# A change to a kernel

A Trainium2 kernel in Tile for eight cores. Each change is traced through the code before it is run; then its result is given, and at the end why.

## The reference

~~~python
import numpy as np
import jax
import jax.numpy as jnp
def _softmax(x, axis=-1):
    return jax.nn.softmax(x, axis=axis)
def _gelu(x):
    return jax.nn.gelu(x, approximate=True)
def _silu(x):
    return jax.nn.silu(x)
def _sigmoid(x):
    return jax.nn.sigmoid(x)
def _layernorm(x, axis=-1, eps=1e-05):
    m = jnp.mean(x, axis=axis, keepdims=True)
    v = jnp.var(x, axis=axis, keepdims=True)
    return (x - m) / jnp.sqrt(v + eps)
def _scatter_add(tgt, idx, src, axis=0):
    return tgt.at[idx].add(src)
def _segment_sum(src, seg, n):
    return jax.ops.segment_sum(src, seg, n)
kernel_name = 'mk_seq_preln_d1_jaxref_r8_30cbd6'
def setup_float32(seed: int=0):
    np.random.seed(seed)
    _w = jnp.asarray
    def _L0_attn_setup():
        import jax, jax.numpy as jnp
        import numpy as np
        DIM = 128
        B, N = (8, 512)
        EPS = 1e-06
        key = jax.random.key(0)
        k1, k2, k3, k4 = jax.random.split(key, 4)
        x = jax.random.normal(k1, (B, N, DIM), dtype=jnp.float32)
        s = 1.0 / np.sqrt(DIM)
        W_qkv = jax.random.uniform(k2, (3 * DIM, DIM), jnp.float32, -s, s)
        W_out = jax.random.uniform(k3, (DIM, DIM), jnp.float32, -s, s)
        b_out = jax.random.uniform(k4, (DIM,), jnp.float32, -s, s)
        return {'x': x, 'W_qkv': W_qkv, 'W_out': W_out, 'b_out': b_out}
    _L0_attn_in = _L0_attn_setup()
    def _L0_ffn_setup():
        import math
        import jax, jax.numpy as jnp
        from jax import lax
        import numpy as np
        E = 16
        K = 2
        CF = 1.25
        key = jax.random.key(0)
        k0, k1, k2, k3, k4 = jax.random.split(key, 5)
        B, S, D, H = (2, 256, 128, 128)
        scale = 0.02
        return {'x': jax.random.normal(k0, (B, S, D), dtype=jnp.float32), 'router_w': jax.random.normal(k1, (D, E), dtype=jnp.float32) * scale, 'gate_w': jax.random.normal(k2, (E, D, H), dtype=jnp.float32) * scale, 'up_w': jax.random.normal(k3, (E, D, H), dtype=jnp.float32) * scale, 'down_w': jax.random.normal(k4, (E, H, D), dtype=jnp.float32) * scale}
    _L0_ffn_in = _L0_ffn_setup()
    _d = {'L0_attn_x': _L0_attn_in['x'], 'L0_attn_W_qkv': _L0_attn_in['W_qkv'], 'L0_attn_W_out': _L0_attn_in['W_out'], 'L0_attn_b_out': _L0_attn_in['b_out'], 'L0_ffn_router_w': _L0_ffn_in['router_w'], 'L0_ffn_gate_w': _L0_ffn_in['gate_w'], 'L0_ffn_up_w': _L0_ffn_in['up_w'], 'L0_ffn_down_w': _L0_ffn_in['down_w']}
    _x0 = _d['L0_attn_x']
    _d['L0_attn_x'] = jax.random.normal(jax.random.fold_in(jax.random.key(0), 1), (16, 256, 128), dtype=_x0.dtype)
    del _x0
    return _d
def reference_float32(L0_attn_x, L0_attn_W_qkv, L0_attn_W_out, L0_attn_b_out, L0_ffn_router_w, L0_ffn_gate_w, L0_ffn_up_w, L0_ffn_down_w):
    def _L0_attn_ref(x, W_qkv, W_out, b_out):
        import jax, jax.numpy as jnp
        import numpy as np
        DIM = 128
        B, N = (8, 512)
        EPS = 1e-06
        qkv = jnp.einsum('bnd,ed->bne', x, W_qkv)
        q, k, v = jnp.split(qkv, 3, axis=-1)
        q = jax.nn.relu(q) + EPS
        k = jax.nn.relu(k) + EPS
        kv = jnp.einsum('bnd,bne->bde', k, v)
        z = 1.0 / (jnp.einsum('bnd,bd->bn', q, k.sum(axis=1)) + EPS)
        attn = jnp.einsum('bnd,bde,bn->bne', q, kv, z)
        return jnp.einsum('bne,fe->bnf', attn, W_out) + b_out
    def _L0_ffn_ref(x, router_w, gate_w, up_w, down_w):
        import math
        import jax, jax.numpy as jnp
        from jax import lax
        import numpy as np
        E = 16
        K = 2
        CF = 1.25
        B, S, D = x.shape
        xf = x.reshape(-1, D)
        T = B * S
        capacity = max(1, math.ceil(T * K / E * CF))
        Cbuf = K * capacity
        logits = xf @ router_w
        probs = jax.nn.softmax(logits, axis=-1)
        w, idx = lax.top_k(probs, K)
        oh = jax.nn.one_hot(idx, E, dtype=w.dtype)
        rank = jnp.cumsum(oh, axis=0) - oh
        myrank = jnp.sum(rank * oh, axis=-1)
        keep = myrank < capacity
        w = jnp.where(keep, w, 0.0)
        flat_e = idx.reshape(-1)
        flat_w = w.reshape(-1)
        keep_f = keep.reshape(-1)
        tok = jnp.repeat(jnp.arange(T, dtype=jnp.int32), K)
        ohk = jax.nn.one_hot(flat_e, E, dtype=jnp.int32) * keep_f[:, None].astype(jnp.int32)
        pos = jnp.cumsum(ohk, axis=0) - ohk
        slot = jnp.sum(pos * ohk, axis=-1)
        e_idx = jnp.where(keep_f, flat_e, E)
        dispatch = jnp.full((E + 1, Cbuf), T, dtype=jnp.int32).at[e_idx, slot].set(tok)
        wbuf = jnp.zeros((E + 1, Cbuf), dtype=w.dtype).at[e_idx, slot].set(flat_w)
        dispatch = dispatch[:E]
        wbuf = wbuf[:E]
        x_pad = jnp.concatenate([xf, jnp.zeros((1, D), xf.dtype)], axis=0)
        xe = x_pad[dispatch]
        gate = jnp.einsum('ecd,edh->ech', xe, gate_w)
        up = jnp.einsum('ecd,edh->ech', xe, up_w)
        hidden = jax.nn.silu(gate) * up
        out = jnp.einsum('ech,ehd->ecd', hidden, down_w)
        out = out * wbuf[:, :, None]
        combined = jnp.zeros((T + 1, D), dtype=xf.dtype).at[dispatch.reshape(-1)].add(out.reshape(-1, D))
        return combined[:T].reshape(B, S, D)
    x = L0_attn_x
    x = x + _L0_attn_ref(_layernorm(x, axis=-1), L0_attn_W_qkv, L0_attn_W_out, L0_attn_b_out)
    x = x + _L0_ffn_ref(_layernorm(x, axis=-1), L0_ffn_router_w, L0_ffn_gate_w, L0_ffn_up_w, L0_ffn_down_w)
    return x
_drawn_inputs = setup_float32
def setup_float32(seed=0):
    import zlib
    import numpy as np
    out = dict(_drawn_inputs(seed))
    spreads = {}
    factors = {'L0_ffn_router_w': 8.0, 'L0_ffn_gate_w': 8.0, 'L0_ffn_up_w': 8.0, 'L0_ffn_down_w': 8.0}
    for name, (base, spread) in spreads.items():
        noise = np.random.default_rng([zlib.crc32(name.encode()), seed]).standard_normal(out[name].shape)
        drawn = base * np.exp(spread * noise) if base else spread * noise
        out[name] = jnp.asarray(drawn.astype(out[name].dtype))
    for name, factor in factors.items():
        out[name] = (out[name] * factor).astype(out[name].dtype)
    return out
def setup_inputs():
    return {k: jnp.asarray(v).astype(jnp.bfloat16) for k, v in setup_float32(0).items()}
def reference(**inputs):
    out = reference_float32(**{k: v.astype(jnp.float32) for k, v in inputs.items()})
    return jax.tree.map(lambda v: v.astype(jnp.bfloat16), out)
~~~

## The kernel

This version passes the check below.

~~~python
import struct
import concourse.bass as bass
import concourse.tile as tile
from concourse import mybir
from concourse.libnrt import CoreAddress, get_dma_mask_from_physical
from concourse.replica_groups import logical_to_physical_core_id
F32 = mybir.dt.float32
BF16 = mybir.dt.bfloat16
AF = mybir.ActivationFunctionType
OP = mybir.AluOpType
AX = mybir.AxisListType
ET = mybir.EngineType
D = 128
E = 16
CAP = 640.0
EPS_HI = struct.unpack("<f", struct.pack("<I", struct.unpack("<I", struct.pack("<f", 1e-6))[0] & 0xFFFF0000))[0]
ALL = ("core_a", "core_b", "hbm")
def input_shard_spec():
    return {"L0_attn_x": (ALL, None, None)}
def kernel(tc: tile.TileContext, ins: dict, outs: list) -> None:
    nc = tc.nc
    x_d = ins["L0_attn_x"]
    wqkv_d = ins["L0_attn_W_qkv"]
    wout_d = ins["L0_attn_W_out"]
    bout_d = ins["L0_attn_b_out"]
    rw_d = ins["L0_ffn_router_w"]
    gw_d = ins["L0_ffn_gate_w"]
    uw_d = ins["L0_ffn_up_w"]
    dw_d = ins["L0_ffn_down_w"]
    out = outs[0]
    V, S, G, T = nc.vector, nc.scalar, nc.gpsimd, nc.tensor
    with (
        tc.sbuf_pool(name="const", bufs=1) as cp,
        tc.sbuf_pool(name="work", bufs=1) as wp,
        tc.sbuf_pool(name="moe", bufs=3) as mp,
        tc.psum_pool(name="psR", bufs=1) as pr_,
        tc.manual_schedule(engines={ET.PE, ET.Activation, ET.DVE, ET.Pool, ET.SP}),
    ):
        x_sb = wp.tile([128, 2, 2, D], BF16, name="x_sb")
        nc.sync.dma_start(
            out=x_sb[:].rearrange("p b j d -> p b (j d)"),
            in_=x_d[:, :, :].rearrange("b (p j) d -> p b (j d)", j=2),
        )
        wout = cp.tile([128, D], BF16, name="wout")
        S.dma_start(out=wout[:], in_=wout_d[:, :])
        wqkv = cp.tile([128, 3, D], BF16, name="wqkv")
        nc.sync.dma_start(out=wqkv[:], in_=wqkv_d[:, :].rearrange("(c e) d -> e c d", c=3))
        bout = cp.tile([128, D], BF16, name="bout")
        nc.sync.dma_start(out=bout[:], in_=bout_d[:].partition_broadcast(128))
        rw = cp.tile([128, E], BF16, name="rw")
        nc.sync.dma_start(out=rw[:], in_=rw_d[:, :])
        gw = cp.tile([128, E, D], BF16, name="gw")
        uw = cp.tile([128, E, D], BF16, name="uw")
        dw = cp.tile([128, E, D], BF16, name="dw")
        for h in range(2):
            s = slice(8 * h, 8 * h + 8)
            nc.sync.dma_start(out=gw[:, s, :], in_=gw_d[s, :, :].rearrange("e d h -> d e h"))
            nc.sync.dma_start(out=uw[:, s, :], in_=uw_d[s, :, :].rearrange("e d h -> d e h"))
        nc.sync.dma_start(out=dw[:], in_=dw_d[:, :, :].rearrange("e d h -> d e h"))
        S.preload_act_table(AF.Sqrt)
        idb = cp.tile([128, 128], BF16, name="idb")
        eps1 = cp.tile([128, 1], F32, name="eps1")
        ones = cp.tile([128, 128], BF16, name="ones")
        mean_w = cp.tile([128, 128], BF16, name="mean_w")
        tri = cp.tile([128, 2, 128], BF16, name="tri")
        sel = cp.tile([8, 8], F32, name="sel")
        vo = wp.tile([128, 4, 130], BF16, name="vo")
        V.memset(eps1[:], 1e-5)
        onef = cp.tile([1, 128], F32, name="onef")
        V.memset(onef[:], 1.0)
        eps6 = cp.tile([1, 2], BF16, name="eps6")
        V.memset(eps6[:, 0:1], EPS_HI)
        V.memset(eps6[:, 1:2], 1e-6 - EPS_HI)
        V.memset(ones[:], 1.0)
        V.memset(tri[:], 1.0)
        V.memset(mean_w[:], 1.0 / D)
        V.memset(sel[:], 1.0)
        V.memset(vo[:, :, 128:129], 1.0)
        G.affine_select(
            out=idb[:], in_=ones[:], pattern=[[1, 128]], base=0, channel_multiplier=-1,
            compare_op=OP.is_equal, fill=0.0,
        )
        x4 = x_sb[:].rearrange("p b j d -> p (b j) d")
        pa_cm = tc.psum_pool(name="psA", bufs=1)
        pa = pa_cm.__enter__()
        def bank(tag, shape, dt, name):
            return pa.tile(shape, dt, name=name, tag=tag)
        warm = pa.tile([128, 128], F32, name="warm", tag="W")
        def spin(n):
            for _ in range(n):
                T.matmul(warm[:], lhsT=ones[:], rhs=ones[:], start=True, stop=True)
        spin(24)
        def ln_sqrt(mv, rs, b):
            S.activation(out=rs[:, 2 * b:2 * b + 2, :], in_=mv[:, :, 1:2], func=AF.Sqrt, bias=eps1[:])
        def ln_apply(mv, rs, src, dst, b):
            V.reciprocal(out=rs[:, 2 * b:2 * b + 2, :], in_=rs[:, 2 * b:2 * b + 2, :])
            for j in range(2):
                t = 2 * b + j
                V.tensor_scalar(
                    out=dst[:, t, :], in0=src[:, t, :], scalar1=mv[:, j, 0:1], scalar2=rs[:, t, :],
                    op0=OP.subtract, op1=OP.mult,
                )
        B2 = range(2)
        rs1 = wp.tile([128, 4, 1], F32, name="rs1")
        xn = wp.tile([128, 4, D], BF16, name="xn")
        xnT = wp.tile([128, 4, 128], BF16, name="xnT")
        k_sb = wp.tile([128, 4, 128], BF16, name="k_sb")
        qT = wp.tile([128, 512], BF16, name="qT")
        kvw = wp.tile([128, 2, 130], BF16, name="kvw")
        wT_ps = pr_.tile([128, 3, 128], BF16, name="wT_ps", tag="rA")
        wT = cp.tile([128, 4, 128], BF16, name="wT")
        wvo_ps = pa.tile([128, 128], F32, name="wvo_ps", tag="V0")
        def bn(src, st, b):
            for j in range(2):
                V.bn_stats(out=st[:, j, :], in_=src[:, 2 * b + j, :])
        def aggr(st, mv):
            for j in range(2):
                V.bn_aggr(out=mv[:, j, :], in_=st[:, j, :])
        st1 = [wp.tile([128, 2, 6], F32, name=f"st1{b}") for b in B2]
        mv1 = [wp.tile([128, 2, 2], F32, name=f"mv1{b}") for b in B2]
        bn(x4, st1[0], 0)
        aggr(st1[0], mv1[0])
        bn(x4, st1[1], 1)
        T.transpose(wT_ps[:, 2, :], wout[:], idb[:])
        T.transpose(wT_ps[:, 0, :], wqkv[:, 0, :], idb[:])
        T.transpose(wT_ps[:, 1, :], wqkv[:, 1, :], idb[:])
        spin(4)
        ln_sqrt(mv1[0], rs1, 0)
        S.copy(out=wT[:, 3, :], in_=wT_ps[:, 2, :])
        S.copy(out=wT[:, 0:2, :], in_=wT_ps[:, 0:2, :])
        ln_apply(mv1[0], rs1, x4, xn, 0)
        aggr(st1[1], mv1[1])
        T.matmul(wvo_ps[:], lhsT=wqkv[:, 2, :], rhs=wT[:, 3, :], start=True, stop=True)
        ln_sqrt(mv1[1], rs1, 1)
        ln_apply(mv1[1], rs1, x4, xn, 1)
        idf = cp.tile([128, 128], F32, name="idf")
        G.tensor_copy(out=idf[:], in_=idb[:])
        rwf = cp.tile([128, E], F32, name="rwf")
        G.tensor_copy(out=rwf[:], in_=rw[:])
        xb = wp.tile([128, 4, D], F32, name="xb")
        for b in B2:
            G.tensor_tensor(
                out=xb[:, 2 * b:2 * b + 2, :], in0=x4[:, 2 * b:2 * b + 2, :],
                in1=bout[:].unsqueeze(1).broadcast_to([128, 2, D]), op=OP.add,
            )
        for i in range(2):
            G.affine_select(
                out=tri[:, i, :], in_=tri[:, i, :], pattern=[[1, 128]], base=0, channel_multiplier=-1,
                compare_op=OP.is_gt if i == 0 else OP.is_ge, fill=0.0,
            )
        strict, incl = tri[:, 0, :], tri[:, 1, :]
        pid = nc.sync.partition_id()
        G.affine_select(
            out=sel[:], in_=sel[:], pattern=[[1, 8]], base=0, channel_multiplier=-1, compare_op=OP.is_gt, fill=0.0
        )
        selc = cp.tile([8, 1], F32, name="selc")
        nc.sync.dma_start(out=selc[:], in_=sel[:, bass.ds(pid, 1)])
        pert = cp.tile([1, 4, E], F32, name="pert")
        G.iota(pert[:], pattern=[[0, 4], [1, E]], base=0, channel_multiplier=0, allow_small_or_imprecise_dtypes=True)
        G.tensor_scalar(out=pert[:], in0=pert[:], scalar1=-2.0e-6, scalar2=0.0, op0=OP.mult, op1=OP.add)
        every = [wp.tile([128, 8, 2, D], BF16, name=f"every{b}") for b in B2]
        for b in B2:
            G.memset(every[b][:], 0.0)
        cm_ps = pr_.tile([128, E], F32, name="cm_ps", tag="rA")
        rwc = cp.tile([128, E], F32, name="rwc")
        v_ps, num_ps, xnT_ps = [], [], []
        def xn_transpose(b):
            xnT_ps.append(bank(f"X{b}", [128, 2, 128], BF16, f"xnT_ps{b}"))
            for j in range(2):
                T.transpose(xnT_ps[b][:, j, :], xn[:, 2 * b + j, :], idb[:])
        k_ps, q_ps = [], []
        def keys_values(b):
            k_ps.append(bank(f"V{b}", [128, 2, 128], F32, f"k_ps{b}"))
            v_ps.append(bank(f"X{b}", [128, 2, 128], F32, f"v_ps{b}"))
            for j in range(2):
                T.matmul(k_ps[b][:, j, :], lhsT=xnT[:, 2 * b + j, :], rhs=wT[:, 1, :], start=True, stop=True)
            for j in range(2):
                T.matmul(v_ps[b][:, j, :], lhsT=xnT[:, 2 * b + j, :], rhs=wT[:, 2, :], start=True, stop=True)
            V.tensor_scalar(
                out=k_sb[:, 2 * b:2 * b + 2, :], in0=k_ps[b][:], scalar1=0.0, scalar2=1e-6, op0=OP.max, op1=OP.add
            )
        def queries(b):
            q_ps.append(bank(f"Q{b}", [128, 256], F32, f"q_ps{b}"))
            T.matmul(
                q_ps[b][:], lhsT=wT[:, 0, :], rhs=xnT[:, 2 * b:2 * b + 2, :].rearrange("p t c -> p (t c)"),
                start=True, stop=True,
            )
        def relu_q(b):
            V.tensor_scalar(
                out=qT[:, 256 * b:256 * b + 256], in0=q_ps[b][:], scalar1=0.0, scalar2=1e-6, op0=OP.max, op1=OP.add
            )
        def v_evac(b):
            S.copy(out=vo[:, 2 * b:2 * b + 2, 0:128], in_=v_ps[b][:])
        def key_value(b):
            kvw_ps = bank(f"V{b}", [128, 129], F32, f"kvw_ps{b}")
            for j in range(2):
                T.matmul(kvw_ps[:], lhsT=k_sb[:, 2 * b + j, :], rhs=vo[:, 2 * b + j, 0:129], start=(j == 0), stop=(j == 1))
            S.copy(out=kvw[:, b, 0:129], in_=kvw_ps[:])
        def den_eps(b):
            n = bank(f"Q{b}", [128, 2, 256], F32, f"num_ps{b}")
            num_ps.append(n)
            for j in range(2):
                for i in range(2):
                    T.matmul(
                        n[:, j, 128:129], lhsT=ones[0:1, :], rhs=eps6[:, i:i + 1],
                        start=(i == 0 and j == 0), stop=False, skip_group_check=True,
                    )
        def numerator(b):
            for j in range(2):
                t = 2 * b + j
                T.matmul(
                    num_ps[b][:, j, 0:129], lhsT=qT[:, 128 * t:128 * t + 128], rhs=kvw[:, b, 0:129],
                    start=False, stop=True, skip_group_check=True,
                )
        xn_transpose(0)
        S.copy(out=xnT[:, 0:2, :], in_=xnT_ps[0][:])
        S.copy(out=wT[:, 2, :], in_=wvo_ps[:])
        spin(3)
        T.matmul(cm_ps[:], lhsT=mean_w[:], rhs=rw[:], start=True, stop=True)
        keys_values(0)
        queries(0)
        relu_q(0)
        xn_transpose(1)
        v_evac(0)
        S.copy(out=xnT[:, 2:4, :], in_=xnT_ps[1][:])
        spin(2)
        key_value(0)
        keys_values(1)
        den_eps(0)
        numerator(0)
        queries(1)
        x1 = wp.tile([128, 4, D], F32, name="x1")
        z = wp.tile([128, 4, 1], F32, name="z")
        rs2 = wp.tile([128, 4, 1], F32, name="rs2")
        xn2 = wp.tile([128, 4, D], BF16, name="xn2")
        xTf = wp.tile([128, 4, 128], F32, name="xTf")
        xTb = wp.tile([128, 512], BF16, name="xTb")
        lgc = pr_.tile([128, 6, E], F32, name="lgc", tag="rA")
        lg, cnt_ps = lgc[:, 0:4, :], lgc[0:1, 4:6, :].rearrange("p a e -> p (a e)")
        def recip_den(b):
            s = slice(2 * b, 2 * b + 2)
            V.reciprocal(out=z[:, s, :], in_=num_ps[b][:, :, 128:129])
        def x1_transpose(b):
            ps = bank(f"X{b}", [128, 2, 128], F32, f"x1T{b}")
            for j in range(2):
                T.transpose(ps[:, j, :], x1[:, 2 * b + j, :], idf[:])
            return ps
        def logits(b):
            for t in (2 * b, 2 * b + 1):
                T.matmul(
                    lgc[:, t, :], lhsT=xTf[:, t, :], rhs=rwc[:], start=False, stop=True, skip_group_check=True
                )
        def xn2_transpose(b):
            xT = bank(f"Q{b}", [128, 2, 128], BF16, f"xT{b}")
            for j in range(2):
                T.transpose(xT[:, j, :], xn2[:, 2 * b + j, :], idb[:])
            return xT
        def residual1(t):
            V.scalar_tensor_tensor(
                out=x1[:, t, :], in0=num_ps[t // 2][:, t % 2, 0:128], scalar=z[:, t, :], in1=xb[:, t, :],
                op0=OP.mult, op1=OP.add,
            )
        recip_den(0)
        relu_q(1)
        v_evac(1)
        key_value(1)
        den_eps(1)
        spin(4)
        numerator(1)
        residual1(0)
        residual1(1)
        st2 = [wp.tile([128, 2, 6], F32, name=f"st2{b}") for b in B2]
        mv2 = [wp.tile([128, 2, 2], F32, name=f"mv2{b}") for b in B2]
        bn(x1, st2[0], 0)
        recip_den(1)
        aggr(st2[0], mv2[0])
        V.tensor_tensor(out=rwc[:], in0=rwf[:], in1=cm_ps[:], op=OP.subtract)
        ps0 = x1_transpose(0)
        ln_sqrt(mv2[0], rs2, 0)
        residual1(2)
        V.reciprocal(out=rs2[:, 0:2, :], in_=rs2[:, 0:2, :])
        residual1(3)
        bn(x1, st2[1], 1)
        aggr(st2[1], mv2[1])
        S.copy(out=xTf[:, 0:2, :], in_=ps0[:])
        spin(10)
        T.matmul(
            lg, lhsT=onef[:], rhs=pert[:].rearrange("p t e -> p (t e)"), start=True, stop=False, skip_group_check=True
        )
        ps1 = x1_transpose(1)
        G.tensor_scalar(
            out=xn2[:, 0, :], in0=x1[:, 0, :], scalar1=mv2[0][:, 0, 0:1], scalar2=rs2[:, 0, :],
            op0=OP.subtract, op1=OP.mult,
        )
        S.copy(out=xTf[:, 2:4, :], in_=ps1[:])
        logits(0)
        ln_sqrt(mv2[1], rs2, 1)
        V.tensor_scalar(
            out=xn2[:, 1, :], in0=x1[:, 1, :], scalar1=mv2[0][:, 1, 0:1], scalar2=rs2[:, 1, :],
            op0=OP.subtract, op1=OP.mult,
        )
        xT0 = xn2_transpose(0)
        logits(1)
        S.copy(out=xTb[:, 0:256], in_=xT0[:].rearrange("p t c -> p (t c)"))
        S.preload_act_table_set("silu_and_others")
        spin(4)
        ln_apply(mv2[1], rs2, x1, xn2, 1)
        spin(2)
        xT1 = xn2_transpose(1)
        spin(4)
        m8 = wp.tile([128, 4, 8], F32, name="m8")
        for t in range(4):
            V.max(out=m8[:, t, :], in_=lgc[:, t, :])
        V.tensor_copy(out=xTb[:, 256:512], in_=xT1[:].rearrange("p t c -> p (t c)"))
        pa_cm.__exit__(None, None, None)
        with tc.psum_pool(name="psC", bufs=1, reuse_waits="tile") as pc:
            h_all = wp.tile([128, E, 512], BF16, name="h_all")
            hw = wp.tile([128, 4, E, 128], BF16, name="hw")
            WB = wp.tile([128, 4, E, 128], BF16, name="WB")
            y = wp.tile([128, 4, D], BF16, name="y")
            GP, UP, SG, US = {}, {}, {}, {}
            def gate(e):
                GP[e] = pc.tile([128, 512], F32, name=f"g_ps{e}", tag="g", bufs=3)
                T.matmul(GP[e][:], lhsT=gw[:, e, :], rhs=xTb[:], start=True, stop=True)
            def up(e):
                UP[e] = pc.tile([128, 512], F32, name=f"u_ps{e}", tag="u", bufs=4)
                T.matmul(UP[e][:], lhsT=uw[:, e, :], rhs=xTb[:], start=True, stop=True)
            def silu(e):
                SG[e] = mp.tile([128, 512], BF16, name="sg", bufs=6)
                S.activation(out=SG[e][:], in_=GP[e][:], func=AF.Silu)
            def evac(e):
                US[e] = mp.tile([128, 512], BF16, name="us", bufs=4)
                S.copy(out=US[e][:], in_=UP[e][:])
            def mul(eng, e):
                u = US[e] if e in US else UP[e]
                eng.tensor_tensor(out=h_all[:, e, :], in0=u[:], in1=SG[e][:], op=OP.mult)
            def weigh(eng, t, a, b):
                eng.tensor_tensor(
                    out=hw[:, t, a:b, :], in0=h_all[:, a:b, 128 * t:128 * t + 128], in1=WB[:, t, a:b, :], op=OP.mult
                )
            oh = wp.tile([128, 4, 2, E], BF16, name="oh")
            oht = oh[:].rearrange("p t k e -> p t (k e)")
            dl = wp.tile([128, 4, E + 1], F32, name="dl")
            th = wp.tile([128, 4, E + 1], F32, name="th")
            om = wp.tile([128, 4, E + 1], F32, name="om")
            r = wp.tile([128, 4, E + 1], F32, name="r")
            w2 = wp.tile([128, 4, 1], F32, name="w2")
            zn = wp.tile([128, 4, 1], F32, name="zn")
            zs = wp.tile([128, 4, 1], F32, name="zs")
            xz = wp.tile([128, 2, D], F32, name="xz")
            ohe = wp.tile([128, 4, 2, E], F32, name="ohe")
            wk = wp.tile([128, 4, 2, E], F32, name="wk")
            wm = wp.tile([128, 8, 4, 2], BF16, name="wm")
            wr = wp.tile([8, 8, 128], BF16, name="wr")
            cntf = wp.tile([1, 32], F32, name="cntf")
            allc = wp.tile([8, 32], F32, name="allc")
            V.tensor_tensor(
                out=oh[:], in0=lg.unsqueeze(2).broadcast_to([128, 4, 2, E]),
                in1=m8[:, :, 0:2].unsqueeze(3).broadcast_to([128, 4, 2, E]), op=OP.is_equal,
            )
            V.tensor_tensor(out=dl[:, :, E:E + 1], in0=m8[:, :, 1:2], in1=m8[:, :, 0:1], op=OP.subtract)
            V.tensor_tensor(
                out=dl[:, :, 0:E], in0=lg, in1=m8[:, :, 0:1].broadcast_to([128, 4, E]), op=OP.subtract
            )
            V.tensor_tensor(out=dl[:], in0=dl[:], in1=rs2[:].broadcast_to([128, 4, E + 1]), op=OP.mult)
            gate(0)
            silu(0)
            for t in range(4):
                T.matmul(
                    cnt_ps, lhsT=ones[:, 0:1], rhs=oht[:, t, :], start=False, stop=(t == 3), skip_group_check=True
                )
            V.tensor_copy(out=cntf[:], in_=cnt_ps)
            up(0)
            S.activation(out=th[:], in_=dl[:], func=AF.Tanh, scale=0.5)
            gate(1)
            silu(1)
            up(1), gate(2)
            silu(2)
            with tc.collective(replica_groups=[list(range(8))], shared_outs=[allc[:]], sems=1) as cc:
                (recv,) = cc.sems
                inc = cc.remote_dma_broadcast_einops(allc[:], cntf[:], remote_sem=recv, repeat="R p f -> S (R p) f")
                cc.wait_inc(recv, inc, acquire=[allc[:]])
            G.tensor_scalar(out=om[:], in0=th[:], scalar1=-1.0, scalar2=1.0, op0=OP.mult, op1=OP.add)
            G.tensor_copy(out=ohe[:, :, 0, :], in_=oh[:, :, 0, :])
            mul(V, 0)
            V.reciprocal(out=r[:], in_=om[:])
            G.tensor_scalar(out=w2[:], in0=r[:, :, E:E + 1], scalar1=2.0, scalar2=-1.0, op0=OP.mult, op1=OP.add)
            G.tensor_tensor(out=ohe[:, :, 1, :], in0=oh[:, :, 1, :], in1=w2[:].broadcast_to([128, 4, E]), op=OP.mult)
            mul(V, 1)
            up(2), gate(3)
            silu(3)
            mul(V, 2)
            cum_ps = pr_.tile([128, 2, 2, 32], F32, name="cum_ps", tag="rA")
            ohv = oh[:].rearrange("p (b j) k e -> p b j (k e)", b=2)
            def acc(o, l, rhs, first=False, last=False):
                T.matmul(o, lhsT=l, rhs=rhs, start=first, stop=last, skip_group_check=True)
            acc(cum_ps[:], strict, ohv[:, :, 1:2, :].broadcast_to([128, 2, 2, 32]), first=True)
            acc(cum_ps[:, :, 0, :], strict, ohv[:, :, 0, :])
            acc(cum_ps[:, :, 1, :], incl, ohv[:, :, 0, :])
            for j in range(2):
                acc(cum_ps[:, 1, :, :], ones[:], ohv[:, 0, j:j + 1, :].broadcast_to([128, 2, 32]))
            up(3), gate(4)
            evac(3)
            mul(G, 3)
            silu(4)
            acc(
                cum_ps[:].rearrange("p b j f -> p (b j) f"), selc[:].broadcast_to([8, 128]),
                allc[:].unsqueeze(1).broadcast_to([8, 4, 32]), last=True,
            )
            V.scalar_tensor_tensor(
                out=wk[:].rearrange("p t k e -> p t (k e)"), in0=cum_ps[:].rearrange("p b j f -> p (b j) f"), scalar=CAP,
                in1=ohe[:].rearrange("p t k e -> p t (k e)"), op0=OP.is_lt, op1=OP.mult,
            )
            V.tensor_reduce(out=zn[:], in_=r[:, :, 0:E], axis=AX.X, op=OP.add)
            V.tensor_tensor(
                out=wm[:].rearrange("p l t g -> p t g l"),
                in0=wk[:, :, 0, :].rearrange("p t (g l) -> p t g l", g=2),
                in1=wk[:, :, 1, :].rearrange("p t (g l) -> p t g l", g=2), op=OP.add,
            )
            up(4), gate(5)
            silu(5)
            mul(V, 4)
            up(5)
            evac(5)
            mul(G, 5)
            gate(6)
            silu(6)
            wr_ps = pr_.tile([8, 8, 128], BF16, name="wr_ps", tag="rA")
            for l in range(8):
                T.transpose(wr_ps[:, l, :], wm[:, l, :, :].rearrange("p t g -> p (t g)"), idb[:])
            V.tensor_scalar(out=zn[:], in0=zn[:], scalar1=2.0, scalar2=-16.0, op0=OP.mult, op1=OP.add)
            V.tensor_copy(out=wr[:], in_=wr_ps[:])
            for g in range(2):
                for t in range(4):
                    row = 2 * t + g
                    nc.sync.dma_start(
                        out=WB[:, t, 8 * g:8 * g + 8, :].rearrange("p e c -> p (e c)"),
                        in_=wr[row:row + 1, :, :].rearrange("o l c -> o (l c)").unsqueeze(1).broadcast_to([1, 128, 1024]),
                    )
            up(6), gate(7)
            silu(7)
            mul(V, 6)
            V.reciprocal(out=zs[:], in_=zn[:])
            G.tensor_scalar(out=xz[:, 0, :], in0=x1[:, 0, :], scalar1=zn[:, 0, :], scalar2=None, op0=OP.mult)
            up(7), gate(8)
            evac(7)
            mul(G, 7)
            silu(8)
            up(8), gate(9)
            silu(9)
            mul(V, 8)
            G.tensor_scalar(out=xz[:, 1, :], in0=x1[:, 1, :], scalar1=zn[:, 1, :], scalar2=None, op0=OP.mult)
            up(9), gate(10)
            silu(10)
            mul(V, 9)
            up(10), gate(11)
            silu(11)
            mul(V, 10)
            o_ps = [None] * 4
            def down(t, a, z, last=False):
                for e in range(a, z):
                    T.matmul(
                        o_ps[t][:], lhsT=hw[:, t, e, :], rhs=dw[:, e, :], start=(e == 0 and t > 1), stop=(last and e == z - 1),
                        skip_group_check=True,
                    )
            def finish(t):
                S.mul(y[:, t, :], o_ps[t][:], zs[:, t, :])
            def finish_add(t):
                V.scalar_tensor_tensor(
                    out=y[:, t, :], in0=o_ps[t][:], scalar=zs[:, t, :], in1=x1[:, t, :], op0=OP.mult, op1=OP.add
                )
            def residual_in(t):
                T.matmul(o_ps[t][:], lhsT=idf[:], rhs=xz[:, t, :], start=True, stop=False, skip_group_check=True)
            weigh(G, 0, 0, 4)
            weigh(V, 0, 4, 8)
            up(11), gate(12)
            evac(11)
            mul(G, 11)
            silu(12)
            weigh(V, 1, 0, 8)
            up(12), gate(13)
            silu(13)
            mul(V, 12)
            up(13), gate(14)
            silu(14)
            evac(13)
            o_ps[0] = pr_.tile([128, 128], F32, name="o_ps0", tag="rA")
            residual_in(0)
            up(14), gate(15)
            silu(15)
            mul(G, 13)
            weigh(G, 3, 0, 6)
            weigh(G, 2, 5, 8)
            mul(V, 14)
            up(15)
            for t in (1, 2):
                o_ps[t] = pc.tile([128, 128], F32, name=f"o_ps{t}", tag="g", bufs=3)
            o_ps[3] = pc.tile([128, 128], F32, name="o_ps3", tag="u", bufs=4)
            down(0, 0, 8)
            residual_in(1)
            down(1, 0, 8)
            weigh(V, 0, 8, 12)
            mul(V, 15)
            down(0, 8, 12)
            weigh(V, 2, 0, 5)
            down(2, 0, 5)
            weigh(V, 1, 8, 12)
            down(1, 8, 12)
            weigh(V, 0, 12, 16)
            down(0, 12, 16, True)
            finish(0)
            weigh(V, 1, 12, 16)
            down(1, 12, 16, True)
            finish(1)
            weigh(V, 2, 8, 16)
            down(3, 0, 6)
            weigh(V, 3, 6, 12)
            weigh(V, 3, 12, 16)
            down(2, 8, 16)
            down(2, 5, 8, True)
            finish_add(2)
            down(3, 6, 12)
            down(3, 12, 16, True)
            finish_add(3)
            parts = [(0, 0, 1), (0, 1, 1), (1, 0, 1), (1, 1, 1)]
            with tc.collective(
                replica_groups=[list(range(8))], shared_outs=[ev[:] for ev in every], sems=4
            ) as cc:
                for arm in tc.SwitchCoreId([ET.Pool], n=128):
                    rank = arm.logical % 8
                    phys = [
                        logical_to_physical_core_id(arm.logical - rank + q, arm.node_id_4) for q in range(8)
                    ]
                    masks = [get_dma_mask_from_physical(p, phys[0]) for p in phys]
                    peer = CoreAddress.from_physical(phys[0])
                    for i, (b, j, n) in enumerate(parts):
                        cc.remote_dma(
                            every[b][:, rank, j:j + n, :].rearrange("p j d -> p (j d)"),
                            y[:, 2 * b + j:2 * b + j + n, :].rearrange("p j d -> p (j d)"),
                            remote_sem=cc.sems[i], pid=peer.pnc, routing_id=peer.rid, dma_engine_mask=masks[rank],
                        )
                    if rank == 0:
                        for i, (b, j, n) in enumerate(parts):
                            cc.wait_inc(
                                cc.sems[i], sum(bin(m).count("1") for m in masks),
                                acquire=[every[b][:, :, j:j + n, :]],
                            )
            for b in B2:
                o_v = out[:, :, :].rearrange("(r b) (p j) d -> b p r (j d)", b=2, j=2)[b]
                nc.sync.dma_start(out=o_v, in_=every[b][:].rearrange("p r j d -> p r (j d)"))
~~~

## The check

Each version is built for the chip and then run in the instruction-level simulator with its race detector on. The run must end, and the outputs must be finite and agree with the reference within bounds. A version can fail by a data race, a semaphore race, a deadlock, NaN or inf, wrong values, a read of memory that it has not written, or a refusal by the build. The simulator fills memory that was never written with NaN and refuses most reads of bytes that still belong to an earlier tile. Tile gives a tile its slot at its first write; tiles of one tag take their slots in the order in which the code first writes them, while other ready work may be reordered; a deadlock over slots is found when the kernel is built. The race detector takes semaphore waits and drains, with what follows from them, as order. Queue order serves between TensorE's matmuls and transposes, except in the row-tile case below; on another engine it does not order a compute instruction's write after an earlier compute instruction's read, whatever the distance. It also counts as data races, when nothing orders them, two engines on one PSUM bank and 32-partition quadrant, reads included; two matmuls from different row tiles of one tiling mode into one bank and quadrant; and two Pool instructions in which different Q7 cores both read or both write the same 16 partitions, the cores being counted from each operand's start partition. A wait on an engine's compute instruction covers its earlier compute instructions. Most reads of SBUF or PSUM bytes last written under another tensor's name are refused, padding included.

## Change 1, to the kernel above

~~~diff
--- before.py
+++ after.py
@@ -63,7 +63,7 @@
         ones = cp.tile([128, 128], BF16, name="ones")
         mean_w = cp.tile([128, 128], BF16, name="mean_w")
         tri = cp.tile([128, 2, 128], BF16, name="tri")
-        sel = cp.tile([8, 8], F32, name="sel")
+        sel = cp.tile([8, 8], BF16, name="sel")
         vo = wp.tile([128, 4, 130], BF16, name="vo")
         V.memset(eps1[:], 1e-5)
         onef = cp.tile([1, 128], F32, name="onef")
@@ -153,7 +153,7 @@
         G.affine_select(
             out=sel[:], in_=sel[:], pattern=[[1, 8]], base=0, channel_multiplier=-1, compare_op=OP.is_gt, fill=0.0
         )
-        selc = cp.tile([8, 1], F32, name="selc")
+        selc = cp.tile([8, 1], BF16, name="selc")
         nc.sync.dma_start(out=selc[:], in_=sel[:, bass.ds(pid, 1)])
         pert = cp.tile([1, 4, E], F32, name="pert")
         G.iota(pert[:], pattern=[[0, 4], [1, E]], base=0, channel_multiplier=0, allow_small_or_imprecise_dtypes=True)
@@ -235,8 +235,8 @@
         xn2 = wp.tile([128, 4, D], BF16, name="xn2")
         xTf = wp.tile([128, 4, 128], F32, name="xTf")
         xTb = wp.tile([128, 512], BF16, name="xTb")
-        lgc = pr_.tile([128, 6, E], F32, name="lgc", tag="rA")
-        lg, cnt_ps = lgc[:, 0:4, :], lgc[0:1, 4:6, :].rearrange("p a e -> p (a e)")
+        lgc = pr_.tile([128, 8, E], F32, name="lgc", tag="rA")
+        lg, cnt_ps = lgc[:, 0:4, :], lgc[0:1, 4:8, :].rearrange("p (b k) e -> p b (k e)", b=2)
         def recip_den(b):
             s = slice(2 * b, 2 * b + 2)
             V.reciprocal(out=z[:, s, :], in_=num_ps[b][:, :, 128:129])
@@ -352,8 +352,8 @@
             wk = wp.tile([128, 4, 2, E], F32, name="wk")
             wm = wp.tile([128, 8, 4, 2], BF16, name="wm")
             wr = wp.tile([8, 8, 128], BF16, name="wr")
-            cntf = wp.tile([1, 32], F32, name="cntf")
-            allc = wp.tile([8, 32], F32, name="allc")
+            cntf = wp.tile([1, 2, 32], BF16, name="cntf")
+            allc = wp.tile([8, 2, 32], BF16, name="allc")
             V.tensor_tensor(
                 out=oh[:], in0=lg.unsqueeze(2).broadcast_to([128, 4, 2, E]),
                 in1=m8[:, :, 0:2].unsqueeze(3).broadcast_to([128, 4, 2, E]), op=OP.is_equal,
@@ -365,10 +365,12 @@
             V.tensor_tensor(out=dl[:], in0=dl[:], in1=rs2[:].broadcast_to([128, 4, E + 1]), op=OP.mult)
             gate(0)
             silu(0)
-            for t in range(4):
-                T.matmul(
-                    cnt_ps, lhsT=ones[:, 0:1], rhs=oht[:, t, :], start=False, stop=(t == 3), skip_group_check=True
-                )
+            for b in B2:
+                for j in range(2):
+                    T.matmul(
+                        cnt_ps[:, b, :], lhsT=ones[:, 0:1], rhs=oht[:, 2 * b + j, :], start=False, stop=(j == 1),
+                        skip_group_check=True,
+                    )
             V.tensor_copy(out=cntf[:], in_=cnt_ps)
             up(0)
             S.activation(out=th[:], in_=dl[:], func=AF.Tanh, scale=0.5)
@@ -378,18 +380,19 @@
             silu(2)
             with tc.collective(replica_groups=[list(range(8))], shared_outs=[allc[:]], sems=1) as cc:
                 (recv,) = cc.sems
-                inc = cc.remote_dma_broadcast_einops(allc[:], cntf[:], remote_sem=recv, repeat="R p f -> S (R p) f")
+                inc = cc.remote_dma_broadcast_einops(
+                    allc[:].rearrange("p b f -> p (b f)"), cntf[:].rearrange("p b f -> p (b f)"), remote_sem=recv,
+                    repeat="R p f -> S (R p) f",
+                )
                 cc.wait_inc(recv, inc, acquire=[allc[:]])
             G.tensor_scalar(out=om[:], in0=th[:], scalar1=-1.0, scalar2=1.0, op0=OP.mult, op1=OP.add)
             G.tensor_copy(out=ohe[:, :, 0, :], in_=oh[:, :, 0, :])
             mul(V, 0)
-            V.reciprocal(out=r[:], in_=om[:])
+            V.reciprocal(out=r[:, :, E:E + 1], in_=om[:, :, E:E + 1])
             G.tensor_scalar(out=w2[:], in0=r[:, :, E:E + 1], scalar1=2.0, scalar2=-1.0, op0=OP.mult, op1=OP.add)
             G.tensor_tensor(out=ohe[:, :, 1, :], in0=oh[:, :, 1, :], in1=w2[:].broadcast_to([128, 4, E]), op=OP.mult)
-            mul(V, 1)
-            up(2), gate(3)
+            gate(3)
             silu(3)
-            mul(V, 2)
             cum_ps = pr_.tile([128, 2, 2, 32], F32, name="cum_ps", tag="rA")
             ohv = oh[:].rearrange("p (b j) k e -> p b j (k e)", b=2)
             def acc(o, l, rhs, first=False, last=False):
@@ -399,30 +402,47 @@
             acc(cum_ps[:, :, 1, :], incl, ohv[:, :, 0, :])
             for j in range(2):
                 acc(cum_ps[:, 1, :, :], ones[:], ohv[:, 0, j:j + 1, :].broadcast_to([128, 2, 32]))
+            for b in B2:
+                acc(
+                    cum_ps[:].rearrange("p b j f -> p (b j) f"), selc[:].broadcast_to([8, 128]),
+                    allc[:, b:b + 1, :].broadcast_to([8, 4, 32]), last=(b == 1),
+                )
+            mul(V, 1)
+            V.scalar_tensor_tensor(
+                out=wk[:].rearrange("p t k e -> p t (k e)"), in0=cum_ps[:].rearrange("p b j f -> p (b j) f"), scalar=CAP,
+                in1=ohe[:].rearrange("p t k e -> p t (k e)"), op0=OP.is_lt, op1=OP.mult,
+            )
+            V.tensor_tensor(
+                out=wm[:].rearrange("p l t g -> p t g l"),
+                in0=wk[:, :, 0, :].rearrange("p t (g l) -> p t g l", g=2),
+                in1=wk[:, :, 1, :].rearrange("p t (g l) -> p t g l", g=2), op=OP.add,
+            )
+            up(2)
+            mul(V, 2)
             up(3), gate(4)
             evac(3)
             mul(G, 3)
             silu(4)
-            acc(
-                cum_ps[:].rearrange("p b j f -> p (b j) f"), selc[:].broadcast_to([8, 128]),
-                allc[:].unsqueeze(1).broadcast_to([8, 4, 32]), last=True,
-            )
-            V.scalar_tensor_tensor(
-                out=wk[:].rearrange("p t k e -> p t (k e)"), in0=cum_ps[:].rearrange("p b j f -> p (b j) f"), scalar=CAP,
-                in1=ohe[:].rearrange("p t k e -> p t (k e)"), op0=OP.is_lt, op1=OP.mult,
-            )
-            V.tensor_reduce(out=zn[:], in_=r[:, :, 0:E], axis=AX.X, op=OP.add)
-            V.tensor_tensor(
-                out=wm[:].rearrange("p l t g -> p t g l"),
-                in0=wk[:, :, 0, :].rearrange("p t (g l) -> p t g l", g=2),
-                in1=wk[:, :, 1, :].rearrange("p t (g l) -> p t g l", g=2), op=OP.add,
-            )
+            wr_ps = pr_.tile([8, 8, 128], BF16, name="wr_ps", tag="rA")
+            for l in range(8):
+                T.transpose(wr_ps[:, l, :], wm[:, l, :, :].rearrange("p t g -> p (t g)"), idb[:])
+            V.tensor_copy(out=wr[:], in_=wr_ps[:])
+            for g in range(2):
+                for t in range(4):
+                    row = 2 * t + g
+                    nc.sync.dma_start(
+                        out=WB[:, t, 8 * g:8 * g + 8, :].rearrange("p e c -> p (e c)"),
+                        in_=wr[row:row + 1, :, :].rearrange("o l c -> o (l c)").unsqueeze(1).broadcast_to([1, 128, 1024]),
+                    )
             up(4), gate(5)
             silu(5)
             mul(V, 4)
+            V.reciprocal(out=r[:, :, 0:E], in_=om[:, :, 0:E])
             up(5)
             evac(5)
             mul(G, 5)
+            V.tensor_reduce(out=zn[:], in_=r[:, :, 0:E], axis=AX.X, op=OP.add)
+            V.tensor_scalar(out=zn[:], in0=zn[:], scalar1=2.0, scalar2=-16.0, op0=OP.mult, op1=OP.add)
             gate(6)
             silu(6)
             wr_ps = pr_.tile([8, 8, 128], BF16, name="wr_ps", tag="rA")
~~~

### Trace

1. The hunks, in the diff's order.
 - `sel` and `selc` become BF16 tiles.
 - `lgc` grows from [128, 6, E] to [128, 8, E] under tag `rA`; `cnt_ps` becomes [1, 2, 32].
 - `cntf` becomes [1, 2, 32] BF16 and `allc` [8, 2, 32] BF16.
 - The count loop becomes two groups of two matmuls.
 - The broadcast uses flattened views of `allc` and `cntf`; `V.reciprocal` on `r` covers only column E; `up(2)`, `mul(V, 1)` and `mul(V, 2)` move.
 - The `selc` matmul becomes two, placed earlier; `wk` and `wm` move up; a block with `wr_ps`, `wr` and the `WB` DMAs is added after `silu(4)`; the rest of the reciprocal, the reduction and the scaling of `zn` go around `up(5)`. The hunk ends with `gate(6)`, `silu(6)` and `wr_ps = pr_.tile(...)` as unchanged context.

2. BF16 `sel` and `selc`. They hold only 0.0 and 1.0, exact in BF16. `V.memset(sel[:], 1.0)` writes before the `affine_select`, and the DMA `sel[:, bass.ds(pid, 1)]` moves 2-byte elements at element-aligned offsets with equal dtypes, so there is no cast on the SP queue. The column picked by the core's id still marks the lower ranks.

3. `lgc` bank and bits. 8 × 16 × 4 = 512 bytes per partition, within one 2 KiB bank. The `pert` matmul has `start=True` and 128 output partitions, so all four quadrants of the bank have their written-bits cleared; `logits` sets bits in columns 0 to 63 only. Do the new count groups begin on clear bits? b=0 writes columns 64 to 95: t=0 overwrites, t=1 adds. b=1 writes columns 96 to 127: t=2 overwrites, t=3 adds. Both are right without a `start`, by the bit rule in the Trainium skill's PSUM page. V reads all 64 columns after the four matmuls, each written.

4. BF16 counts. Is rounding possible in `cntf`? Each half covers 2 × 128 = 256 tokens, and an expert is chosen at most once per token per k, so a count lies in 0 to 256. BF16 carries 8 significand bits, so every integer to 256 is exact. The split into halves is what keeps this exact.

5. Broadcast. One row was 32 × 4 = 128 bytes and is now 64 × 2 = 128 bytes. Both flattened views are contiguous, source and destination dtypes agree, and `acquire=[allc[:]]` names the whole tile. The semaphore count still comes from `inc`. Nothing changes in its ordering.

6. The two `selc` matmuls. For b=0 and b=1, `allc[:, b:b + 1, :].broadcast_to([8, 4, 32])` gives 128 columns, matching `cum_ps` as [128, 4, 32]. Both are `start=False` after the `first=True` matmul over all of `cum_ps`, so they add. Both operands are BF16, and the sum is the total of lower ranks. The K=8 operand starts at partition 0, as does the K=128 one.

7. Does the earlier wait on `allc` block a cycle? PE order is `gate(3)`, the `acc` calls, `up(2)`, `up(3)`, `gate(4)`, transposes. `cntf` needs only `cnt_ps`, issued long before. `gate(3)` needs the g slot of `gate(0)`, released by `silu(0)`; `gate(4)` needs that of `gate(1)`, released by `silu(1)`. `mul(V, 1)` uses `up(1)`, issued before the collective. `wk` needs `ohe`, which G fills from `r[:, :, E:E + 1]`, written before on V. V then meets `mul(V, 2)` after `up(2)` on PE, which does not depend on V's later work. `cum_ps` takes the `rA` slot after the V readers of `lgc`, and the new `wr_ps` takes it after `wk`. No cycle forms.

8. Split `r`. `w2` reads column E, written by the first reciprocal. The second writes columns 0 to 15 from `om`, before `tensor_reduce` reads them. All bytes read are written.

9. The new `wr_ps` block. Eight transposes of [128, 8] BF16 each write 128 columns, 8 × 128 × 2 = 2048 bytes, one bank. `V.tensor_copy` fills `wr`, then eight DMAs fill `WB`. Was the old block taken away? The hunk's old side counts 30 lines, ending at the context line `wr_ps = pr_.tile([8, 8, 128], BF16, name="wr_ps", tag="rA")`, and no later hunk exists. So the old lines below stay: eight transposes again, `V.tensor_scalar(out=zn[:], in0=zn[:], scalar1=2.0, scalar2=-16.0, ...)`, `V.tensor_copy(out=wr[:], ...)` and eight DMAs again.

10. Effects of the repeat on memory. `wm` is unchanged, so `wr` and `WB` receive the same values. The second `wr_ps` waits on the first copy's read; the second copy to `wr` waits on the eight DMA reads; the DMAs rewrite `WB` before the first `weigh`. Tile makes these write-after-read and write-after-write waits from tile accesses. This is waste, with no cycle and no unordered pair.

11. Effect on `zn`. With d = l − max, om = 1 − tanh(d/2), so r = (1 + e^d)/2, and the sum over 16 gives (16 + Z)/2, where Z is the softmax denominator. The first scaling gives 2·(16 + Z)/2 − 16 = Z, the correct value. The retained scaling then gives 2Z − 16. For Z = 3 this is −10; for Z = 16 it is 16; only Z = 16 is a fixed point.

12. Where that goes. `V.reciprocal(out=zs[:], in_=zn[:])` follows, and `xz` is formed from the same wrong `zn`. For t = 0 and 1, y = zs·(moe + x1·zn), so x1 survives and moe is scaled by 1/(2Z − 16). For t = 2 and 3, `finish_add` gives moe·zs + x1, the same. At Z = 3 the expert term is multiplied by −0.1 instead of 0.333, so its sign flips.

13. Size of the error. Weights have spread 0.02 × 8 = 0.16, so gate and up values have spread about 1.8, and the expert output is of order one to several before weighting. An error of the order of the expert term reaches nearly every output element. Z is a positive sum between 1 and 16, and an exact 8.0 in fp32, needed for inf, is improbable; values close to 8 give large but finite results.

14. Forecast. The counts, banks, broadcast and schedule hold. The doubled `zn` scaling is certain on every schedule, and neither race, hang nor refusal comes before it. The run should end with finite outputs that disagree with the reference.

Verdict before the run: it gives wrong values (chance of passing: 3 in 100).

### Result

The version gave wrong values.

~~~text
AssertionError: relative error 1.076907e+00 > 2e-2
assert 1.0769065800443334 < 0.02
~~~

## Trying a fix

Steps 9 and 11 found it: the old block after `silu(6)` remains, so `zn` is scaled twice, to 2Z − 16. The relative error 1.076907 against 2e-2 fits the wrongly scaled expert term. The moved block and the first scaling already suffice, so the whole leftover goes.

~~~diff
--- before.py
+++ after.py
@@ -446,16 +446,4 @@
             gate(6)
             silu(6)
-            wr_ps = pr_.tile([8, 8, 128], BF16, name="wr_ps", tag="rA")
-            for l in range(8):
-                T.transpose(wr_ps[:, l, :], wm[:, l, :, :].rearrange("p t g -> p (t g)"), idb[:])
-            V.tensor_scalar(out=zn[:], in0=zn[:], scalar1=2.0, scalar2=-16.0, op0=OP.mult, op1=OP.add)
-            V.tensor_copy(out=wr[:], in_=wr_ps[:])
-            for g in range(2):
-                for t in range(4):
-                    row = 2 * t + g
-                    nc.sync.dma_start(
-                        out=WB[:, t, 8 * g:8 * g + 8, :].rearrange("p e c -> p (e c)"),
-                        in_=wr[row:row + 1, :, :].rearrange("o l c -> o (l c)").unsqueeze(1).broadcast_to([1, 128, 1024]),
-                    )
             up(6), gate(7)
             silu(7)
~~~

With one scaling left, `zn` is Z before `zs` and `xz` read it. One set of transposes, one copy and eight DMAs still fill all of `wr` and `WB` before `weigh`. `o_ps[0]` now takes the `rA` slot after the first copy of `wr_ps`, a wait that Tile makes. The remaining risk is a second numeric slip hidden by the large error; the halved counts stay at most 256, so it looks small. Chance of passing: 94 in 100.

The patched version passed the check.

The pass confirms that the leftover block held the whole fault, and that the BF16 counts, the split groups and the early `selc` matmuls agree with the reference in the simulator; the patched version was not run on a chip. The patch cures the fault and gives up no part of the change. Only the `zn` line had to go; removing it alone, with the repeated transposes, copy and DMAs kept, was not run.

## Why change 1 failed

The code decides this, with plain arithmetic: an in-place affine update such as `zn = 2*zn - 16` is right only if it runs once on each fresh sum. Before the change the kernel held this line once, after `V.tensor_reduce`, which kept it right. The other lines of the old block only repeat identical values.

A chip would be harmed too, since the same instructions compute the same wrong factor.

The trace in hindsight. The forecast was right, and by the real cause. Step 9 decided it, by counting the old side of the last hunk (30 lines, ending at the `wr_ps` context line) and so finding the old block still in place; step 11 drew the numeric consequence. Recounted: 256 tokens per half, 2048 bytes for `wr_ps`, columns 64 to 127 for the counts, 128 bytes per broadcast row, a spread of about 1.8 for gate and up. The patched version passes with the BF16 counts, the split groups, the early `selc` matmuls and the moved block, which settles those doubts for the simulator. No second fault showed; the repeat that step 10 called waste is gone from the patched version. Step 13's size estimate was rough, but pointed the right way.

To carry over. When a change moves a block earlier, check that the old copy is gone, and sort its lines into those that may run twice (copies and transposes whose sources are unchanged and whose results nothing has altered in between) and in-place updates such as `zn = 2*zn - 16`, which may not.
